# A change to a kernel

A Trainium2 kernel in raw Bass. Each change is traced through the code before it is run; then its result is given, and at the end why.

## The inputs

From the reference program:

~~~python
kernel_name = 'mk_metaformer_d4_conv_nchw512_r4_a529e8'
~~~

The reference program's inputs, by name, type and shape:

~~~text
x: float32 [4, 128, 16, 16]
L0_conv_w_top: float32 [16, 128, 1, 1]
L0_conv_b_top: float32 [16]
L0_conv_w_center: float32 [16, 128, 1, 1]
L0_conv_b_center: float32 [16]
L0_conv_w_bottom: float32 [128, 128, 3, 3]
L0_conv_b_bottom: float32 [128]
L0_conv_w_out: float32 [128, 128, 3, 3]
L0_conv_b_out: float32 [128]
L0_ffn_gate_w: float32 [1, 128, 8]
L0_ffn_experts: float32 [8, 128, 128]
L1_conv_K_w: float32 [49, 128]
L1_conv_K_b: float32 [49]
L1_conv_conv0_w: float32 [128, 128]
L1_conv_conv0_b: float32 [128]
L1_conv_ln_w: float32 [128, 7, 7]
L1_conv_ln_b: float32 [128, 7, 7]
L1_conv_conv1_w: float32 [128, 128]
L1_conv_conv1_b: float32 [128]
L1_ffn_Wg: float32 [128, 8]
L1_ffn_W1: float32 [8, 128, 512]
L1_ffn_W2: float32 [8, 512, 128]
L2_conv_w_offset: float32 [3, 1, 3]
L2_conv_w_deform: float32 [1, 1, 3]
L2_conv_b_deform: float32 [1]
L2_ffn_Wg: float32 [128, 8]
L2_ffn_W1: float32 [8, 128, 512]
L2_ffn_b1: float32 [8, 512]
L2_ffn_W2: float32 [8, 512, 128]
L2_ffn_b2: float32 [8, 128]
L3_conv_conv_w: float32 [128, 1, 1, 1]
L3_conv_scale: float32 [1]
L3_conv_wf: float32 [1]
L3_ffn_w1: float32 [8, 128, 256]
L3_ffn_b1: float32 [8, 256]
L3_ffn_w2: float32 [8, 256, 128]
L3_ffn_b2: float32 [8, 128]
L3_ffn_wg: float32 [128, 8]
L3_ffn_bg: float32 [8]
~~~

## The kernel

This version passes the check below. Parts that the changes do not touch are left out, as marked.

~~~python
from contextlib import ExitStack
import numpy as np
import concourse.bass as bass
from concourse import mybir
F32 = mybir.dt.float32
F32R = mybir.dt.float32r
BF16 = mybir.dt.bfloat16
ALU = mybir.AluOpType
ACT = mybir.ActivationFunctionType
AX = mybir.AxisListType
C = 128
B = 4
SIDE = 16
PIX = SIDE * SIDE
N = B * PIX
HALF = N // 2
TT = N // C
PAD = SIDE + 2
PAB = 16
E = 8
TOPK0 = N // B // E
KW = 7
KK = KW * KW
POOL_T = 5
TH = 0.01
SALIENCY_AREA = 56 * 56
BIG = 3.0e38
GRID = SIDE + KW // 2
FREQ = (GRID * GRID - 1) // 2
QF = -(-(1 + 3 * FREQ) // C)
PARAM = {}
# ... lines 32 to 38 left out
    PARAM[_name] = (sum(c for _, c in PARAM.values()), _cols)
PARAM_COLS = sum(c for _, c in PARAM.values())
CONST = {}
for _name, _cols in [("center", C), ("mean", C), ("eps6", 1), ("eps5", 1), ("ident", C), ("ones", C),
                     ("minus_i", 1), ("shift", 3 * C), ("base", 3 * C)]:
    CONST[_name] = (sum(c for _, c in CONST.values()), _cols)
NORM_CONSTS = CONST["ident"][0]
CONST_COLS = sum(c for _, c in CONST.values())
UNITS = 2 * E
MOE = [
    dict(layer=1, ln=3, q=4, act="Silu", router="Wg1", b1=None, b2=None),
    dict(layer=2, ln=5, q=4, act="Gelu", router="Wg2", b1="L2_b1", b2="L2_b2"),
    dict(layer=3, ln=7, q=2, act="Relu", router="wg3", b1="L3_b1", b2="L3_b2"),
]
START_CLOCK = 7
LAST_COLUMNS = (slice(0, HALF // 2), slice(HALF // 2, HALF))
LN_EPS = ["eps6", "eps5"] * 4
SIGNALS = [
    "x0_loaded", "x1_loaded", "params_loaded", "norm_consts_loaded", "consts_loaded", "wb_loaded", "wo_loaded", "we_loaded", "dft_loaded", "rows_stored", "scores0_in", "scores1_in",
    "moe1_loaded", "moe2_loaded", "moe3_loaded", "stored",
    "borders_zero", "quiet_zero", "wb_split", "wo_split", "we_split", "pool_step",
    "centered", "squared", "variance", "log_var", "rstd", "normed", "norm_hi", "norm_lo",
    "dve_step",
    "proj_done", "top_ready", "center_ready", "scores_done", "score_max", "max_turned", "max_diag", "max_spread",
    "neg_max", "exp_done", "exp_summed", "exp_recip",
    "bottom_done", "bottom_biased", "bottom_turned", "bottom_ready", "mixed", "mix_added", "mix_hi", "mix_lo",
    "out_conv_done", "x1_ready",
    "gates_done", "expert_out", "expert_kept", "sink_in", "sink_sum", "plan_turned", "plan_ready",
    "gate_ready", "gated", "gated_sum", "pool_gated", "pool_sum",
    "picked", "picked_turned", "combined", "combined_turned", "x2_ready",
    "keys_done", "key_max", "key_exp", "key_diag", "key_turned", "key_ready", "img_turned", "img_ready_act", "img_ready_dve",
    "filt_done", "filt_in", "filt0_done", "stat_in", "stat_sum", "filt_rstd_ln", "filt_rstd", "filt_act", "filt1_done", "filt1_ready",
    "img_freq", "img_freq_kept", "filt_freq", "freq_mult", "img_back", "x3_ready",
    "pooled_in", "offset_done", "pos_ready", "dist_done", "hat_ready", "deform_done", "deform_exp", "x5_ready",
    "alpha_in", "one_added", "sal_done", "sal_rectified", "sal_ready", "sal_sig", "x7_ready",
    "logits_done", "exp_in", "exp_out", "routed", "route_turned", "rows_ready",
    "w1_split", "w2_high", "w2_split", "hidden_sums", "hidden", "hidden_hi_act", "hidden_hi_dve", "hidden_lo", "part_sums", "scaled",
    "state_added", "last_sums", "last_scaled", "last_added",
]
def metaformer(nc, dram, out):
    ctx = ExitStack()
    with ctx:
        def sb(name, shape, dt=F32, scope=ctx):
            return scope.enter_context(nc.sbuf_tensor(name, shape, dt))
        s = {name: ctx.enter_context(nc.semaphore(name)) for name in SIGNALS}
        x = sb("x", [C, N])
        xn = sb("xn", [C, N])
        xh = sb("xh", [C, N], F32R)
        xl = sb("xl", [C, N], F32R)
        sq = sb("sq", [C, N])
        rstd = sb("rstd", [C, N])
        par = sb("par", [C, PARAM_COLS])
        cst = sb("cst", [C, CONST_COLS])
        quiet = sb("quiet", [C, 512], BF16)
        wa = sb("wa", [C, E, 1024])
        wb = sb("wb", [C, E, 1024])
        dft_x = sb("dft_x", [C, 2, QF * C])
        dft_k = sb("dft_k", [KK, QF * C])
        dft_o = sb("dft_o", [C, QF, PIX])
        shiftw = sb("shiftw", [C, 3, C])
        small = sb("small", [C, 1024])
        ps = ctx.enter_context(nc.psum_tensor("ps", [C, 8, 512], F32))
        with ExitStack() as scope:
            xp = sb("xp", [C, B, PAD, PAD], scope=scope)
            xph = sb("xph", [C, B, PAD, PAD], F32R, scope)
            xpl = sb("xpl", [C, B, PAD, PAD], F32R, scope)
            yp = sb("yp", [C, B, PAD, PAD], scope=scope)
            w33 = sb("w33", [C, 2, 9 * C], scope=scope)
            w33h = sb("w33h", [C, 2, 9 * C], F32R, scope)
            w33l = sb("w33l", [C, 2, 9 * C], F32R, scope)
            expo = sb("expo", [C, B, 2, PIX], scope=scope)
            bot = sb("bot", [C, N], scope=scope)
            bot_t = sb("bot_t", [C, TT, C], scope=scope)
            top = sb("top", [PAB, N], scope=scope)
            cen = sb("cen", [PAB, N], scope=scope)
            we = sb("we", [C, E * C], scope=scope)
            weh = sb("weh", [C, E * C], F32R, scope)
            wel = sb("wel", [C, E * C], F32R, scope)
        picked = bot[0:E, :]
        with ExitStack() as scope:
            img_t = sb("img_t", [C, TT, C], scope=scope)
            key_d = sb("key_d", [KK, B, KK], scope=scope)
            keye = sb("keye", [KK, N], scope=scope)
            key_t = sb("key_t", [C, TT, KK], scope=scope)
            filt = sb("filt", [C, 4, B, KK], scope=scope)
            filt_t = sb("filt_t", [KK, B * C], scope=scope)
            img_f = sb("img_f", [C, QF, B * C], scope=scope)
            prod_f = sb("prod_f", [C, QF, B * C], scope=scope)
        pos = img_f[:, 0:3, :].rearrange("p a (b c) -> p (a b) c", b=4)
        hat = prod_f[:, 0:3, :].rearrange("p a (b c) -> p (a b) c", b=4)
        spread = img_t[:, 0:4, :]
        fm = sq
        with ExitStack() as scope:
            hid = sb("hid", [C, 2, 4, 512], scope=scope)
            hidh = sb("hidh", [C, 2, 4, 512], F32R, scope)
            hidl = sb("hidl", [C, 2, 4, 512], F32R, scope)
            rows = sb("rows", [E, N], scope=scope)
            scores_all = sb("scores_all", [C, 2, N], scope=scope)
            wst_h = sb("wst_h", [C, 2, 1024], F32R, scope)
            wst_l = sb("wst_l", [C, 2, 1024], F32R, scope)
        parts = rstd
        at = [0]
        def piece(cols, rows=C):
            at[0] += cols
            assert at[0] <= 1024
            return small[0:rows, at[0] - cols:at[0]]
        mx, mx4, mxd, nmx, es, rs = piece(4), piece(1, B), piece(4, B), piece(4), piece(4), piece(4)
        plan, r8, r8b, top8 = piece(64), piece(8), piece(8), piece(8, E)
        pick_w, cnt = piece(64), piece(8)
        kmx, kbias, kes, krs = [piece(4, KK) for _ in range(4)]
        st = piece(4)
        pool4, wpool, gate4 = piece(4), piece(12), piece(4)
        lg, lg2, ew, oh1, oh2, wgt, rem, tops, pair, m8 = [piece(64) for _ in range(9)] + [piece(8)]
        neg_wf, neg_b = piece(1), piece(1)
        gate, share = oh1, oh2
        def p(name, rows=C):
            at0, cols = PARAM[name]
            return par[0:rows, at0:at0 + cols]
        def k(name, rows=C):
            at0, cols = CONST[name]
            return cst[0:rows, at0:at0 + cols]
        ident = k("ident")
        def half(t, h):
            return t[:, h * HALF:(h + 1) * HALF]
        def bank(n, rows=C, cols=512, first=0):
            return ps[0:rows, n, first:first + cols]
        def f32(t):
            return t.bitcast(F32)
        def tiles(t):
            return t.rearrange("p (t e) -> p t e", e=E)
        def over(t, n):
            return t.unsqueeze(2).to_broadcast([t.shape[0], t.shape[1], n])
        def again(t, n):
            return t.unsqueeze(1).to_broadcast([t.shape[0], n, t.shape[1]])
        def inside(t, b):
            return t[:, b, 1:1 + SIDE, 1:1 + SIDE]
        def x_ready(eng, version, h):
            if version == 0:
                eng.wait_ge(s[f"x{h}_loaded"], 16)
            elif version in (4, 6, 8):
                eng.wait_ge(s["state_added"], UNITS * (version // 2 - 1) - 1 + h)
            else:
                eng.wait_ge(s[f"x{version}_ready"], h + 1)
        def wait_count(eng, name, value):
            if not isinstance(value, int) or value > 0:
                eng.wait_ge(s[name], value)
        CHUNKS = [sum(MOE[j]["q"] for j in range(m)) * UNITS for m in range(3)]
        block = ctx.enter_context(nc.Block())
        @block.sync
        def _(sp):
            def load_scores(m, e, q):
                sp.dma_start(scores_all[:, q, :], dram["rows"][m, e:e + 1, :].to_broadcast([C, N])).then_inc(s[f"scores{q}_in"], 16)
            def spread_scores(m):
                sp.wait_ge(s["rows_ready"], 2 * m + 2)
                sp.dma_start(dram["rows"][m], rows[:]).then_inc(s["rows_stored"], 16)
                sp.wait_ge(s["rows_stored"], 16 * (m + 1))
                for q in range(2):
                    wait_count(sp, "scaled", UNITS * m + 2 * (q - 1))
                    load_scores(m, q, q)
                for i in range(E // 2 - 1):
                    for q in range(2):
                        sp.wait_ge(s["scaled"], i * 4 + (UNITS * m + 2 * (q + 1)))
                        load_scores(m, i * 2 + (q + 2), q)
            sp.dma_start(cst[:, 0:NORM_CONSTS], dram["consts"][:, 0:NORM_CONSTS]).then_inc(s["norm_consts_loaded"], 16)
# ... lines 203 to 216 left out
            spread_scores(0)
            sp.wait_ge(s["w2_split"], E)
            sp.dma_start(wa[:, :, 0:512], dram["moe3"]).then_inc(s["moe3_loaded"], 16)
            spread_scores(1)
# ... lines 221 to 227 left out
        def _(pool):
# ... lines 229 to 231 left out
            def split(hi, lo, src, done, n):
                pool.tensor_copy(hi, src).then_inc(s["pool_step"], 1)
                pool.wait_ge(s["pool_step"], n)
                pool.tensor_tensor(lo, src, f32(hi), ALU.subtract).then_inc(done, 1)
# ... lines 236 to 253 left out
            for m, spec in enumerate(MOE):
                src = wb if spec["layer"] == 2 else wa
                unit0 = UNITS * m
                if m == 0:
                    x_ready(pool, 2, 1)
                pool.wait_ge(s[f"moe{spec['layer']}_loaded"], 16)
                def split_half(e, q, first, done):
                    at0, at1 = first * spec["q"] * C, (first + 1) * spec["q"] * C
                    pool.tensor_copy(wst_h[:, q, at0:at1], src[:, e, at0:at1])
                    pool.drain()
                    pool.tensor_tensor(wst_l[:, q, at0:at1], src[:, e, at0:at1], f32(wst_h[:, q, at0:at1]),
                                       ALU.subtract).then_inc(s[done], 1)
                def split_first(e, q):
                    wait_count(pool, "hidden_sums", e * (2 * spec["q"]) + (CHUNKS[m] - 2 * spec["q"]))
                    split_half(e, q, 0, "w1_split")
                def split_second(e, q, high_by_act=False):
                    if high_by_act:
                        at0, at1 = spec["q"] * C, 2 * spec["q"] * C
                        pool.tensor_tensor(wst_l[:, q, at0:at1], src[:, e, at0:at1], f32(wst_h[:, q, at0:at1]),
                                           ALU.subtract).then_inc(s["w2_split"], 1)
                        return
                    wait_count(pool, "part_sums", e * 2 + (unit0 - 2))
                    split_half(e, q, 1, "w2_split")
                def add_parts(e, halves=(0, 1), high_by_act=False):
                    for h in halves:
                        if high_by_act and h == 1:
                            pool.wait_ge(s["w2_high"], e + 1)
                        pool.wait_ge(s["scaled"], e * 2 + (unit0 + h + 1))
                        pool.tensor_tensor(half(x, h), half(x, h), half(parts, h), ALU.add).then_inc(s["state_added"], 1)
                for q in range(2):
# ... lines 284 to 292 left out
        def _(pe):
            def mm3(o, wh, wl, xhi, xlo, start=True, stop=True):
                pe.matmul(o, wh, xhi, start=start, stop=False)
                pe.matmul(o, wl, xhi, start=False, stop=False)
                return pe.matmul(o, wh, xlo, start=False, stop=stop)
            def center(n, h):
                x_ready(pe, n, h)
                pe.matmul(bank(h), k("center"), half(x, h), start=True, stop=True).then_inc(s["centered"], 1)
            def variance(n, h):
                pe.wait_ge(s["squared"], 2 * n + h + 1)
                pe.matmul(bank(2 + h), k("mean"), half(sq, h), start=True, stop=True).then_inc(s["variance"], 1)
            def norm(n, halves=(0, 1)):
                for h in halves:
                    center(n, h)
                for h in halves:
                    variance(n, h)
            def keep_clock(n, b):
                for _ in range(n):
                    pe.matmul(bank(b), quiet[:, 0:C], quiet[:], start=True, stop=True)
# ... lines 312 to 334 left out
            def scores(b):
                pe.wait_ge(s["top_ready"], b // 2 + 1)
                pe.wait_ge(s["center_ready"], b // 2 + 1)
                if b == 0:
                    pe.wait_ge(s["top_ready"], 2)
                    pe.wait_ge(s["center_ready"], 2)
                for j in range(2):
                    last = pe.matmul(bank(b, cols=PIX, first=j * PIX), top[:, b * PIX + j * C:b * PIX + (j + 1) * C],
                                     cen[:, b * PIX:(b + 1) * PIX], start=True, stop=True)
                last.then_inc(s["scores_done"], 1)
            def turn_max():
                pe.wait_ge(s["consts_loaded"], 16)
                pe.wait_ge(s["score_max"], B)
                pe.transpose(bank(6, B, C), mx, ident).then_inc(s["max_turned"], 1)
            def spread_max():
                pe.wait_ge(s["max_diag"], 1)
                pe.matmul(bank(6, cols=B, first=256), k("ones", B), mxd, start=True, stop=True).then_inc(s["max_spread"], 1)
# ... lines 352 to 370 left out
            def gates(h):
                pe.wait_ge(s["normed"], 3 + h)
                if h == 0:
                    pe.wait_ge(s["x1_ready"], 1)
                for t in range(4 * h, 4 * h + 4):
                    last = pe.matmul(bank(4, cols=E, first=t * E), xn[:, t * C:(t + 1) * C], p("gate_w"), start=True, stop=True)
                return last
# ... lines 378 to 388 left out
            def expert_rows(n):
                t, g = divmod(n, 2)
                if n >= 4:
                    pe.wait_ge(s["expert_kept"], n - 3)
                o = bank(ring[n % 4])
                cols, ecols = slice(t * C, (t + 1) * C), slice(g * 512, (g + 1) * 512)
                pe.matmul(o, xh[:, cols], weh[:, ecols], start=True, stop=False)
                pe.matmul(o, xh[:, cols], wel[:, ecols], start=False, stop=False)
                pe.matmul(o, xl[:, cols], weh[:, ecols], start=False, stop=True).then_inc(s["expert_out"], 1)
# ... lines 398 to 433 left out
            def img_pieces(*numbers):
                for n in numbers:
                    q, j = divmod(n, 2)
                    if n == 8:
                        pe.wait_ge(s["img_freq_kept"], 1)
                    ins = pe.matmul(bank(q % 4), dft_x[:, j, q * C:(q + 1) * C],
                                    img_t.rearrange("p (b j) c -> p j b c", j=2)[:, j], start=(j == 0), stop=(j == 1))
                    if j == 1:
                        ins.then_inc(s["img_freq"], 1)
# ... lines 443 to 472 left out
            img_pieces(8, 9)
            pe.wait_ge(s["filt1_ready"], 1)
            fring = [5, 6, 7]
            def filt_freq(q):
                if q >= 3:
                    pe.wait_ge(s["freq_mult"], q - 2)
                pe.matmul(bank(fring[q % 3]), dft_k[:, q * C:(q + 1) * C], filt_t[:], start=True, stop=True).then_inc(s["filt_freq"], 1)
            filt_freq(0)
            filt_freq(1)
            pe.wait_ge(s["img_freq_kept"], QF)
            for q in range(QF):
                if q + 2 < QF:
                    filt_freq(q + 2)
                pe.wait_ge(s["freq_mult"], q + 1)
                for b in range(B):
                    last = pe.matmul(bank(b, cols=PIX), prod_f[:, q, b * C:(b + 1) * C], dft_o[:, q, :],
                                     start=(q == 0), stop=(q == QF - 1))
                    if q == QF - 1 and b % 2:
                        last.then_inc(s["img_back"], 1)
            def mixture(m):
                spec = MOE[m]
                q_n, n = spec["q"], spec["ln"]
                sets = 4 // q_n
                norm(n)
                keep_clock(5, 7)
                for h in range(2):
                    pe.wait_ge(s["normed"], 2 * n + h + 1)
                    for t in range(4 * h, 4 * h + 4):
                        last = pe.matmul(bank(4, cols=E, first=t * E), xn[:, t * C:(t + 1) * C], p(spec["router"]),
                                         start=True, stop=True)
                last.then_inc(s["logits_done"], 1)
                def front(e, h, q, peeled=False):
                    if h == 0:
                        pe.wait_ge(s["w1_split"], e + (E * m + 1))
                    for f in range(q_n):
                        if not peeled and (sets == 1 or not isinstance(e, int) or e > 0):
                            wait_count(pe, "hidden", e * (2 * q_n) + (CHUNKS[m] + q_n * (h - sets) + f + 1))
                        mm3(bank(h % sets * q_n + f), wst_h[:, q, f * C:(f + 1) * C], wst_l[:, q, f * C:(f + 1) * C],
                            half(xh, h), half(xl, h)).then_inc(s["hidden_sums"], 1)
                def back(e, h, q, columns=(slice(0, HALF),)):
                    wait_count(pe, "scaled", e * 2 + (UNITS * m + h - (3 if m else 1)))
                    if h == 0:
                        pe.wait_ge(s["w2_split"], e + (E * m + 1))
                    for cols in columns:
                        o = bank(6 - 2 * q + h)
                        if cols is not columns[-1]:
                            pe.wait_ge(s["scaled"], UNITS * (m + 1) - 3)
                            o = bank(6)
                        for f in range(q_n):
                            pe.wait_ge(s["hidden_lo"], e * (2 * q_n) + (CHUNKS[m] + q_n * h + f + 1))
                            first = (q_n + f) * C
                            last = mm3(o[:, cols], wst_h[:, q, first:first + C], wst_l[:, q, first:first + C],
                                       hidh[:, h, f, cols], hidl[:, h, f, cols], start=(f == 0), stop=(f == q_n - 1))
                        last.then_inc(s["part_sums" if cols is columns[-1] else "last_sums"], 1)
                def expert(e, q):
                    front(e, 1, q)
                    back(e, 0, q)
                    front(e + 1, 0, 1 - q)
                    back(e, 1, q)
                pe.wait_ge(s["norm_hi"], 4 + 2 * m + 1)
                pe.wait_ge(s["norm_lo"], 4 + 2 * m + 1)
                front(0, 0, 0, peeled=True)
                pe.wait_ge(s["norm_hi"], 4 + 2 * m + 2)
                pe.wait_ge(s["norm_lo"], 4 + 2 * m + 2)
                front(0, 1, 0)
                pe.wait_ge(s["routed"], m + 1)
                for t in range(TT):
                    last = pe.transpose(bank(4 + t // 4, E, C, t % 4 * C), wgt[:, t * E:(t + 1) * E], ident)
                    if t % 4 == 3:
                        last.then_inc(s["route_turned"], 1)
                back(0, 0, 0)
                front(1, 0, 1)
                pe.wait_ge(s["rows_ready"], 2 * m + 2)
                back(0, 1, 0)
                for i in range(E // 2 - 1):
                    for q in range(2):
                        expert(i * 2 + (1 + q), 1 - q)
                front(E - 1, 1, 1)
                back(E - 1, 0, 1)
                back(E - 1, 1, 1, LAST_COLUMNS)
            mixture(0)
            norm(4)
            keep_clock(10, 7)
            for b in range(B):
                if b % 2 == 0:
                    pe.wait_ge(s["pooled_in"], b // 2 + 1)
                    if b:
                        pe.wait_ge(s["normed"], 10)
                pe.matmul(bank(b if b in (0, 3) else 7 - b, cols=3 * C), spread[:, b, :], shiftw.rearrange("p k i -> p (k i)"),
                          start=True, stop=True).then_inc(s["offset_done"], 1)
            for b in range(B):
                keep_clock(3, 7)
                pe.wait_ge(s["hat_ready"], b + 1)
                for j in range(3):
                    last = pe.matmul(bank(2 - b // 2, cols=1, first=b), hat[:, 3 * b + j, :], wpool[:, 3 * b + j:3 * b + j + 1],
                                     start=(j == 0), stop=(j == 2))
                if b % 2:
                    last.then_inc(s["deform_done"], 1)
            keep_clock(3, 7)
            mixture(1)
            norm(6)
            keep_clock(10, 7)
            for b in range(B):
                if b == 2:
                    keep_clock(1, 7)
                if b % 2 == 0:
                    pe.wait_ge(s["alpha_in"], b // 2 + 1)
# ... lines 580 to 586 left out
        def _(act):
            def norm(n, split=None):
                if n == 0:
                    act.wait_ge(s["norm_consts_loaded"], 16)
                if n in (0, 4, 6):
                    act.preload_act_table_set("natural_log_exp_and_others")
                def square(h):
                    act.wait_ge(s["centered"], 2 * n + h + 1)
                    act.activation(half(sq, h), bank(h), ACT.Square).then_inc(s["squared"], 1)
                def inverse_root(h):
                    act.wait_ge(s["variance"], 2 * n + h + 1)
                    act.activation(half(rstd, h), bank(2 + h), ACT.Ln, bias=k(LN_EPS[n])).then_inc(s["log_var"], 1)
                    act.wait_ge(s["log_var"], 2 * n + h + 1)
                    act.activation(half(rstd, h), half(rstd, h), ACT.Exp, scale=-0.5).then_inc(s["rstd"], 1)
                def high_part(h):
                    if split is not None:
                        act.wait_ge(s["normed"], 2 * n + h + 1)
                        act.activation(half(xh, h), half(xn, h), ACT.Copy).then_inc(s["norm_hi"], 1)
                if n == 1:
                    for h in range(2):
                        square(h)
                        inverse_root(h)
                        high_part(h)
                else:
                    for work in (square, inverse_root, high_part):
                        for h in range(2):
                            work(h)
                            if n == 7 and work is square and h == 0:
                                act.preload_act_table_set("natural_log_exp_and_others")
            norm(0)
            for h in range(2):
                act.wait_ge(s["normed"], h + 1)
                act.activation(xph[:, 2 * h:2 * h + 2].rearrange("p b y x -> p (b y x)"),
                               xp[:, 2 * h:2 * h + 2].rearrange("p b y x -> p (b y x)"), ACT.Copy).then_inc(s["norm_hi"], 1)
            for h in range(2):
                act.wait_ge(s["proj_done"], 2 * h + 1)
                act.activation(half(top, h), bank(h, PAB), ACT.Identity, bias=p("b_top", PAB)).then_inc(s["top_ready"], 1)
            def bottom_bias(h):
                act.wait_ge(s["bottom_done"], h + 1)
                act.activation(half(bot, h), bank(4 + h), ACT.Identity, bias=p("b_bottom")).then_inc(s["bottom_biased"], 1)
            bottom_bias(0)
            for b in range(B):
                act.wait_ge(s["neg_max"], 1)
                act.activation(expo[:, b].rearrange("p j n -> p (j n)"), bank(b), ACT.Exp, bias=nmx[:, b:b + 1],
                               accum_out=es[:, b:b + 1]).then_inc(s["exp_done"], 1)
            bottom_bias(1)
            for h in range(2):
                act.wait_ge(s["mix_added"], 2 * h + 2)
                act.activation(xph[:, 2 * h:2 * h + 2].rearrange("p b y x -> p (b y x)"),
                               yp[:, 2 * h:2 * h + 2].rearrange("p b y x -> p (b y x)"), ACT.Copy).then_inc(s["mix_hi"], 1)
            norm(1, split=1)
            for n in range(2 * TT):
                act.wait_ge(s["expert_out"], n + 1)
                t, g = divmod(n, 2)
                act.activation(wb[:, t, g * 512:(g + 1) * 512], bank([0, 1, 6, 7][n % 4]), ACT.Copy).then_inc(s["expert_kept"], 1)
            act.wait_ge(s["expert_kept"], 2 * TT)
            act.wait_ge(s["gate_ready"], 1)
            for e in range(E):
                for t in range(POOL_T):
                    y = wb[:, t, e * C:(e + 1) * C]
                    last = act.activation(y, y, ACT.Copy, scale=gate[:, t * E + e:t * E + e + 1])
                last.then_inc(s["gated"], 1)
            norm(2)
            for b in range(B):
                if b % 2 == 0:
                    act.wait_ge(s["key_max"], b // 2 + 1)
                act.activation(keye[:, b * PIX:(b + 1) * PIX], bank(4 + b // 2, KK, PIX, b % 2 * PIX), ACT.Exp,
                               bias=kbias[:, b:b + 1], accum_out=kes[:, b:b + 1]).then_inc(s["key_exp"], 1)
                if b == 1:
                    act.wait_ge(s["img_turned"], 1)
                    act.activation(img_t[:, 0:4, :].rearrange("p t c -> p (t c)"), bank(6), ACT.Copy).then_inc(s["img_ready_act"], 1)
            for q in range(QF):
                act.wait_ge(s["img_freq"], q + 1)
                act.activation(img_f[:, q, :], bank(q % 4), ACT.Copy).then_inc(s["img_freq_kept"], 1)
                if q == 2:
                    act.wait_ge(s["stat_sum"], 2)
                    act.activation(st, bank(7, cols=B, first=B), ACT.Ln, bias=k("eps5"), scale=1.0 / (C * KK)).then_inc(s["filt_rstd_ln"], 1)
                    act.wait_ge(s["filt_rstd_ln"], 1)
                    act.activation(st, st, ACT.Exp, scale=-0.5).then_inc(s["filt_rstd"], 1)
            def mixture(m):
                spec = MOE[m]
                q_n, n = spec["q"], spec["ln"]
                func = {"Silu": ACT.Silu, "Gelu": ACT.Gelu, "Relu": ACT.Relu}[spec["act"]]
                norm(n, split=1)
                def route_exp():
                    act.wait_ge(s["exp_in"], m + 1)
                    act.activation(ew, lg2, ACT.Exp).then_inc(s["exp_out"], 1)
                if spec["act"] != "Relu":
                    route_exp()
                def hidden(e, h, after_first=None):
                    wait_count(act, "part_sums", e * 2 + (UNITS * m + h - 1))
                    for f in range(q_n):
                        chunk = e * (2 * q_n) + (CHUNKS[m] + q_n * h + f + 1)
                        act.wait_ge(s["hidden_sums"], chunk)
                        bias = 0.0
                        if spec["b1"]:
                            bias = p(spec["b1"])[:, e * q_n + f:e * q_n + f + 1]
                        act.activation(hid[:, h, f, :], bank(h % (4 // q_n) * q_n + f), func, bias=bias).then_inc(s["hidden"], 1)
                        if f == 0 and after_first:
                            after_first()
                        if f % 2 == 0:
                            act.wait_ge(s["hidden"], chunk)
                            act.activation(hidh[:, h, f, :], hid[:, h, f, :], ACT.Copy).then_inc(s["hidden_hi_act"], 1)
                hidden(0, 0, after_first=route_exp if spec["act"] == "Relu" else None)
                hidden(0, 1)
                if spec["layer"] == 3:
                    for h in range(2):
                        act.wait_ge(s["route_turned"], 2 * m + h + 1)
                        act.activation(half(rows, h), bank(4 + h, E), ACT.Copy).then_inc(s["rows_ready"], 1)
                def second_high(e, q):
                    at0, at1 = q_n * C, 2 * q_n * C
                    act.wait_ge(s["part_sums"], e * 2 + (UNITS * m - 2))
                    act.activation(wst_h[:, q, at0:at1], wa[:, e, at0:at1], ACT.Copy).then_inc(s["w2_high"], 1)
                for i in range(E // 2 - 1):
                    for q in range(2):
                        for h in range(2):
                            hidden(i * 2 + (1 + q), h)
                        if spec["layer"] == 3:
                            second_high(i * 2 + (2 + q), q)
                for h in range(2):
                    hidden(E - 1, h)
            mixture(0)
            norm(4)
            def gate_exp(h):
                act.wait_ge(s["deform_done"], h + 1)
                act.activation(gate4[:, 2 * h:2 * h + 2], bank(2 - h, cols=2, first=2 * h), ACT.Exp, bias=neg_b,
                               scale=-1.0).then_inc(s["deform_exp"], 1)
            for b in range(B):
                act.wait_ge(s["pos_ready"], b + 1)
                seg = pos[:, 3 * b:3 * b + 3, :].rearrange("p a c -> p (a c)")
                act.activation(seg, seg, ACT.Abs, bias=k("minus_i")).then_inc(s["dist_done"], 1)
                act.wait_ge(s["dist_done"], b + 1)
                act.activation(hat[:, 3 * b:3 * b + 3, :].rearrange("p a c -> p (a c)"), seg, ACT.Relu,
                               bias=1.0, scale=-1.0).then_inc(s["hat_ready"], 1)
                if b >= 2:
                    gate_exp(b - 2)
            mixture(1)
            norm(6)
            act.preload_act_table_set("sigmoid_and_others")
# ... lines 726 to 732 left out
        def _(dve):
            steps = [0]
            def step(ins):
                steps[0] += 1
                ins.then_inc(s["dve_step"], 1)
                dve.wait_ge(s["dve_step"], steps[0])
            def norm(n, split=None):
                for h in range(2):
                    norm_half(n, h)
                if split is not None:
                    for h in range(2):
                        norm_low(n, h, split)
            def norm_half(n, h):
                dve.wait_ge(s["rstd"], 2 * n + h + 1)
                if n == 0:
                    dve.wait_ge(s["borders_zero"], 1)
                    dve.tensor_tensor(xp[:, 2 * h:2 * h + 2, 1:1 + SIDE, 1:1 + SIDE],
                                      bank(h).rearrange("p (b y x) -> p b y x", b=2, y=SIDE),
                                      half(rstd, h).rearrange("p (b y x) -> p b y x", b=2, y=SIDE),
                                      ALU.mult).then_inc(s["normed"], 1)
                else:
                    dve.tensor_tensor(half(xn, h), bank(h), half(rstd, h), ALU.mult).then_inc(s["normed"], 1)
            def norm_low(n, h, split):
                dve.wait_ge(s["norm_hi"], split + h + 1)
                dve.wait_ge(s["normed"], 2 * n + h + 1)
                dve.tensor_tensor(half(xl, h), half(xn, h), f32(half(xh, h)), ALU.subtract).then_inc(s["norm_lo"], 1)
# ... lines 759 to 785 left out
            step(dve.tensor_scalar(neg_wf, p("wf"), -1.0, None, ALU.mult))
            step(dve.memset(pair, -BIG))
            step(dve.tensor_scalar(neg_b, p("b_deform"), -1.0, None, ALU.mult))
            for g in range(2):
# ... lines 790 to 871 left out
            dve.wait_ge(s["key_turned"], 1)
            dve.tensor_copy(key_t.rearrange("p t k -> p (t k)"), bank(4, cols=TT * KK)).then_inc(s["key_ready"], 1)
            dve.wait_ge(s["filt_done"], 1)
            f0, f1, f2, f3 = [filt[:, j] for j in range(4)]
            def flat(t):
                return t.rearrange("p b k -> p (b k)")
            dve.tensor_copy(flat(f0), bank(5, cols=B * KK)).then_inc(s["filt_in"], 1)
            dve.wait_ge(s["filt0_done"], 1)
            step(dve.tensor_scalar(flat(f1), bank(6, cols=B * KK), p("conv0_b"), None, ALU.add))
            dve.tensor_reduce(st, f1, AX.X, ALU.add).then_inc(s["stat_in"], 1)
            dve.wait_ge(s["stat_sum"], 1)
            step(dve.scalar_tensor_tensor(f1, over(bank(7, cols=B), KK), 1.0 / (C * KK), f1, ALU.mult, ALU.subtract))
            step(dve.tensor_tensor(f2, f1, f1, ALU.mult))
            dve.tensor_reduce(st, f2, AX.X, ALU.add).then_inc(s["stat_in"], 1)
            step(dve.scalar_tensor_tensor(f0, f1, -1.0, again(p("ln_w"), B), ALU.mult, ALU.mult))
            dve.wait_ge(s["filt_rstd"], 1)
            for b in range(B):
                last = dve.scalar_tensor_tensor(f1[:, b], f0[:, b], st[:, b:b + 1], p("ln_b"), ALU.mult, ALU.add)
            step(last)
            dve.tensor_scalar(flat(f3), flat(f1), 0.0, None, ALU.max).then_inc(s["filt_act"], 1)
            dve.wait_ge(s["filt1_done"], 1)
            dve.tensor_tensor(filt_t.rearrange("p (b c) -> p b c", b=B), bank(4, KK).rearrange("p (b c) -> p b c", b=B),
                              again(p("conv1_b", KK), B), ALU.add).then_inc(s["filt1_ready"], 1)
            for q in range(QF):
                dve.wait_ge(s["filt_freq"], q + 1)
                dve.wait_ge(s["img_freq_kept"], q + 1)
                dve.tensor_tensor(prod_f[:, q, :], bank([5, 6, 7][q % 3]), img_f[:, q, :], ALU.mult).then_inc(s["freq_mult"], 1)
            for h in range(2):
                dve.wait_ge(s["img_back"], h + 1)
                dve.tensor_tensor(half(x, h).rearrange("p (b n) -> p b n", b=2), ps[:, 2 * h:2 * h + 2, 0:PIX],
                                  half(x, h).rearrange("p (b n) -> p b n", b=2), ALU.add).then_inc(s["x3_ready"], 1)
            def mixture(m):
                spec = MOE[m]
                q_n, n = spec["q"], spec["ln"]
                def front(e, h, chunks=range(q_n)):
                    for f in chunks:
                        pair = e * q_n + (CHUNKS[m] // 2 + (q_n * h + f) // 2 + 1)
                        if f % 2 == 1:
                            dve.wait_ge(s["hidden"], e * (2 * q_n) + (CHUNKS[m] + q_n * h + f + 1))
                            dve.tensor_copy(hidh[:, h, f, :], hid[:, h, f, :]).then_inc(s["hidden_hi_dve"], 1)
                            dve.wait_ge(s["hidden_hi_dve"], pair)
                        else:
                            dve.wait_ge(s["hidden_hi_act"], pair)
                        dve.tensor_tensor(hidl[:, h, f, :], hid[:, h, f, :], f32(hidh[:, h, f, :]),
                                          ALU.subtract).then_inc(s["hidden_lo"], 1)
                norm(n, split=4 + 2 * m)
                dve.wait_ge(s["logits_done"], m + 1)
                if spec["layer"] == 3:
                    step(dve.tensor_tensor(tiles(lg), tiles(bank(4, cols=64)), again(p("bg3"), TT), ALU.add))
                else:
                    step(dve.tensor_copy(lg, bank(4, cols=64)))
                def largest():
                    for t in range(TT):
                        last = dve.max(tops[:, t * E:(t + 1) * E], lg[:, t * E:(t + 1) * E])
                        if t < TT - 1:
                            last.then_inc(s["dve_step"], 1)
                            steps[0] += 1
                    step(last)
                if spec["layer"] == 2:
                    step(dve.tensor_reduce(m8, tiles(lg), AX.X, ALU.max))
                else:
                    largest()
                first = m8 if spec["layer"] == 2 else tiles(tops)[:, :, 0]
                dve.tensor_tensor(tiles(lg2), tiles(lg), over(first, E), ALU.subtract).then_inc(s["exp_in"], 1)
                if spec["layer"] == 2:
                    dve.wait_ge(s["exp_out"], m + 1)
                    step(dve.tensor_reduce(r8, tiles(ew), AX.X, ALU.add))
                    step(dve.reciprocal(r8b, r8))
                    step(dve.tensor_tensor(tiles(lg), tiles(ew), over(r8b, E), ALU.mult))
                    largest()
                step(dve.tensor_copy(tiles(pair)[:, :, 0:2], tiles(tops)[:, :, 0:2]))
                for t in range(TT):
                    last = dve.match_replace(oh1[:, t * E:(t + 1) * E], pair[:, t * E:(t + 1) * E], lg[:, t * E:(t + 1) * E], BIG)
                    if t < TT - 1:
                        last.then_inc(s["dve_step"], 1)
                        steps[0] += 1
                step(last)
                dve.wait_ge(s["exp_out"], m + 1)
                values = lg if spec["layer"] == 2 else ew
                step(dve.scalar_tensor_tensor(wgt, oh1, BIG, values, ALU.is_equal, ALU.mult))
                step(dve.tensor_reduce(r8, tiles(wgt), AX.X, ALU.add))
                if spec["layer"] == 2:
                    step(dve.tensor_scalar(r8, r8, 1e-6, None, ALU.add))
                step(dve.reciprocal(r8b, r8))
                dve.tensor_tensor(tiles(wgt), tiles(wgt), over(r8b, E), ALU.mult).then_inc(s["routed"], 1)
                front(0, 0, range(q_n // 2))
                if spec["layer"] != 3:
                    for h in range(2):
                        dve.wait_ge(s["route_turned"], 2 * m + h + 1)
                        dve.tensor_copy(half(rows, h), bank(4 + h, E)).then_inc(s["rows_ready"], 1)
                front(0, 0, range(q_n // 2, q_n))
                def back(e, h, q, loads):
                    score = scores_all[:, q, :]
                    unit = e * 2 + (UNITS * m + h + 1)
                    dve.wait_ge(s["part_sums"], unit)
                    dve.wait_ge(s[f"scores{q}_in"], loads)
                    wait_count(dve, "state_added", e * 2 + (UNITS * m + h - 1))
                    if spec["b2"]:
                        dve.scalar_tensor_tensor(half(parts, h), bank(6 - 2 * q + h), p(spec["b2"])[:, e:e + 1], half(score, h),
                                                 ALU.add, ALU.mult).then_inc(s["scaled"], 1)
                    else:
                        dve.tensor_tensor(half(parts, h), bank(6 - 2 * q + h), half(score, h), ALU.mult).then_inc(s["scaled"], 1)
                def expert(e, q, loads):
                    front(e, 1)
                    back(e, 0, q, loads)
                    front(e + 1, 0)
                    back(e, 1, q, loads)
                loads0 = 16 * (E // 2 * m + 1)
                front(0, 1)
                front(1, 0)
                back(0, 0, 0, loads0)
                back(0, 1, 0, loads0)
                for i in range(E // 2 - 1):
                    expert(i * 2 + 1, 1, i * 16 + loads0)
                    expert(i * 2 + 2, 0, i * 16 + (loads0 + 16))
                loads = 16 * (E // 2) * (m + 1)
                front(E - 1, 1)
                back(E - 1, 0, 1, loads)
                dve.wait_ge(s["state_added"], UNITS * (m + 1) - 2)
                dve.wait_ge(s["scaled"], UNITS * (m + 1) - 1)
                dve.tensor_tensor(half(x, 0), half(x, 0), half(parts, 0), ALU.add).then_inc(s["state_added"], 1)
                for cols in LAST_COLUMNS:
                    last = cols is LAST_COLUMNS[-1]
                    if last:
                        dve.wait_ge(s["part_sums"], UNITS * (m + 1))
                    else:
                        dve.wait_ge(s["last_sums"], m + 1)
                    sums, part = bank(5 if last else 6)[:, cols], half(parts, 1)[:, cols]
                    weight, state = half(scores_all[:, 1, :], 1)[:, cols], half(x, 1)[:, cols]
                    if spec["b2"]:
                        ins = dve.scalar_tensor_tensor(part, sums, p(spec["b2"])[:, E - 1:E], weight, ALU.add, ALU.mult)
                    else:
                        ins = dve.tensor_tensor(part, sums, weight, ALU.mult)
                    if last:
                        ins.then_inc(s["scaled"], 1)
                        dve.wait_ge(s["scaled"], UNITS * (m + 1))
                        dve.wait_ge(s["last_added"], m + 1)
                    else:
                        ins.then_inc(s["last_scaled"], 1)
                        dve.wait_ge(s["last_scaled"], m + 1)
                    dve.tensor_tensor(state, state, part, ALU.add).then_inc(s["state_added" if last else "last_added"], 1)
            def norm_and_pool(n, h):
                norm_half(n, h)
                dve.wait_ge(s["normed"], 2 * n + h + 1)
                step(dve.tensor_reduce(pool4[:, 2 * h:2 * h + 2], half(xn, h).rearrange("p (b n) -> p b n", b=2), AX.X, ALU.add))
                return pool4[:, 2 * h:2 * h + 2], spread[:, 2 * h:2 * h + 2, :]
# ... lines 1018 to 1024 left out
            for b in range(B):
                dve.wait_ge(s["offset_done"], b + 1)
                seg = pos[:, 3 * b:3 * b + 3, :].rearrange("p a c -> p (a c)")
                step(dve.tensor_tensor(seg, bank(b if b in (0, 3) else 7 - b, cols=3 * C), k("base"), ALU.add))
                dve.tensor_scalar(seg, seg, 0.0, C - 1.0, ALU.max, ALU.min).then_inc(s["pos_ready"], 1)
            for h in range(2):
# ... lines 1031 to 1051 left out
def constants():
# ... lines 1053 to 1071 left out
    def rows(first, a, b, c):
        n = first.shape[0]
        return np.concatenate([first, a, b, c, np.zeros((n, pad))], 1)
    to_x = rows(np.ones((PIX, 1)), ar + ai, ar, ai)
    to_k = rows(np.ones((KK, 1)), br, bi - br, br + bi)
    re, im = 2 * ar, 2 * ai
    back = rows(np.ones((PIX, 1)), re + im, im, -re).T / GRID ** 2
    f32 = np.float32
    return {
        "consts": packed,
        "dft_x": np.ascontiguousarray(to_x.reshape(2, C, QF * C).transpose(1, 0, 2)).astype(f32),
        "dft_k": np.ascontiguousarray(to_k).astype(f32),
        "dft_o": np.ascontiguousarray(back.reshape(QF, C, PIX).transpose(1, 0, 2)).astype(f32),
    }
def laid_out(a):
    def col(v, rows=C):
        m = np.zeros((C, v.shape[-1] if v.ndim > 1 else 1), np.float32)
        m[:v.shape[0]] = v.reshape(v.shape[0], -1)
        return m
    def every(v):
        v = np.asarray(v).reshape(1, -1)
        return np.broadcast_to(v, (C, v.shape[1]))
# ... lines 1094 to 1108 left out
    def experts(w1, w2, q):
        return np.concatenate([w1.transpose(1, 0, 2), w2.reshape(E, q, C, C).transpose(2, 0, 1, 3).reshape(C, E, q * C)], 2)
# ... lines 1111 to 1120 left out
def kernel(**inputs):
# ... lines 1122 to 1126 left out
    for name, v in given.items():
        v = np.ascontiguousarray(v)
        arrays[f"in_{name}"] = v
        dram[name] = nc.dram_tensor(f"in_{name}", v.shape, mybir.dt.from_np(v.dtype), kind="ExternalInput").ap()
    dram["rows"] = nc.dram_tensor("rows_scratch", (len(MOE), E, N), F32, kind="Internal").ap()
    out = nc.dram_tensor("out_0", (B, C, PIX), F32, kind="ExternalOutput").ap()
# ... lines 1133 to 1136 left out
~~~

## The check

Each version is built for the chip and then run in the instruction-level simulator with its race detector on. The run must end, and the outputs must be finite and agree with the reference within bounds. A version can fail by a data race, a semaphore race, a deadlock, NaN or inf, wrong values, a read of memory that it has not written, or a refusal by the build. The simulator fills memory that was never written with NaN and refuses most reads of bytes that still belong to an earlier tile.

## Change 1, to the kernel above

~~~diff
--- before.py
+++ after.py
@@ -72,7 +72,7 @@
     "pooled_in", "offset_done", "pos_ready", "dist_done", "hat_ready", "deform_done", "deform_exp", "x5_ready",
     "alpha_in", "one_added", "sal_done", "sal_rectified", "sal_ready", "sal_sig", "x7_ready",
     "logits_done", "exp_in", "exp_out", "routed", "route_turned", "rows_ready",
-    "w1_split", "w2_high", "w2_split", "hidden_sums", "hidden", "hidden_hi_act", "hidden_hi_dve", "hidden_lo", "part_sums", "scaled",
+    "w1_split", "w2_high", "w2_split", "hidden_sums", "hidden", "hidden_hi_act", "hidden_lo", "part_sums", "scaled",
     "state_added", "last_sums", "last_scaled", "last_added",
 ]
 def metaformer(nc, dram, out):
@@ -129,7 +129,6 @@
         spread = img_t[:, 0:4, :]
         fm = sq
         with ExitStack() as scope:
-            hid = sb("hid", [C, 2, 4, 512], scope=scope)
             hidh = sb("hidh", [C, 2, 4, 512], F32R, scope)
             hidl = sb("hidl", [C, 2, 4, 512], F32R, scope)
             rows = sb("rows", [E, N], scope=scope)
@@ -506,7 +505,7 @@
                         pe.wait_ge(s["w1_split"], e + (E * m + 1))
                     for f in range(q_n):
                         if not peeled and (sets == 1 or not isinstance(e, int) or e > 0):
-                            wait_count(pe, "hidden", e * (2 * q_n) + (CHUNKS[m] + q_n * (h - sets) + f + 1))
+                            wait_count(pe, "hidden_lo", e * (2 * q_n) + (CHUNKS[m] + q_n * (h - sets) + f + 1))
                         mm3(bank(h % sets * q_n + f), wst_h[:, q, f * C:(f + 1) * C], wst_l[:, q, f * C:(f + 1) * C],
                             half(xh, h), half(xl, h)).then_inc(s["hidden_sums"], 1)
                 def back(e, h, q, columns=(slice(0, HALF),)):
@@ -681,12 +680,11 @@
                         bias = 0.0
                         if spec["b1"]:
                             bias = p(spec["b1"])[:, e * q_n + f:e * q_n + f + 1]
-                        act.activation(hid[:, h, f, :], bank(h % (4 // q_n) * q_n + f), func, bias=bias).then_inc(s["hidden"], 1)
+                        sums = bank(h % (4 // q_n) * q_n + f)
+                        act.activation(hidh[:, h, f, :], sums, func, bias=bias).then_inc(s["hidden_hi_act"], 1)
+                        act.activation(sums, sums, func, bias=bias).then_inc(s["hidden"], 1)
                         if f == 0 and after_first:
                             after_first()
-                        if f % 2 == 0:
-                            act.wait_ge(s["hidden"], chunk)
-                            act.activation(hidh[:, h, f, :], hid[:, h, f, :], ACT.Copy).then_inc(s["hidden_hi_act"], 1)
                 hidden(0, 0, after_first=route_exp if spec["act"] == "Relu" else None)
                 hidden(0, 1)
                 if spec["layer"] == 3:
@@ -905,14 +903,10 @@
                 q_n, n = spec["q"], spec["ln"]
                 def front(e, h, chunks=range(q_n)):
                     for f in chunks:
-                        pair = e * q_n + (CHUNKS[m] // 2 + (q_n * h + f) // 2 + 1)
-                        if f % 2 == 1:
-                            dve.wait_ge(s["hidden"], e * (2 * q_n) + (CHUNKS[m] + q_n * h + f + 1))
-                            dve.tensor_copy(hidh[:, h, f, :], hid[:, h, f, :]).then_inc(s["hidden_hi_dve"], 1)
-                            dve.wait_ge(s["hidden_hi_dve"], pair)
-                        else:
-                            dve.wait_ge(s["hidden_hi_act"], pair)
-                        dve.tensor_tensor(hidl[:, h, f, :], hid[:, h, f, :], f32(hidh[:, h, f, :]),
+                        chunk = e * (2 * q_n) + (CHUNKS[m] + q_n * h + f + 1)
+                        dve.wait_ge(s["hidden_hi_act"], chunk)
+                        dve.wait_ge(s["hidden"], chunk)
+                        dve.tensor_tensor(hidl[:, h, f, :], bank(h % (4 // q_n) * q_n + f), f32(hidh[:, h, f, :]),
                                           ALU.subtract).then_inc(s["hidden_lo"], 1)
                 norm(n, split=4 + 2 * m)
                 dve.wait_ge(s["logits_done"], m + 1)
~~~

### Trace

1. The hunks, in order.
 - SIGNALS: the semaphore `hidden_hi_dve` goes.
 - SBUF: `hid` [C, 2, 4, 512] goes; `hidh` and `hidl` stay.
 - PE `front`: the wait before refilling a hidden bank moves from `hidden` to `hidden_lo`, with the same target expression.
 - ACT `hidden`: `func` runs twice. It goes from `bank(h % (4 // q_n) * q_n + f)` into `hidh` (incrementing `hidden_hi_act`), then from that bank in place (incrementing `hidden`). The `Copy` for even f, and its wait, go.
 - DVE `front`: the odd-f copy goes. Both ACT semaphores are awaited at `chunk`, then the subtract reads the PSUM bank and `hidh`.

2. Names. Is `hid` or `hidden_hi_dve` still used in a printed line? ACT and DVE now name `hidh`, `hidl`, `sums` and `bank(...)` only. The printed users of both names are in the diff, so neither is left dangling. Removing `hid` cannot raise the SBUF total, so no space sum is needed.

3. Operands. The in-place activation writes fp32 into PSUM, and the Trainium skill's PSUM page allows ScalarE 4-byte writes there. The subtract has one PSUM tensor input (the bank) and one SBUF input (`f32(hidh)`), so the limit of one PSUM input per VectorE instruction is kept. `hidh` is F32R and was already an activation output in the earlier `Copy`. All operands are 128 partitions by 512 columns, one full bank. Nothing here is illegal.

4. Counts of `hidden_hi_act`. It used to rise for even f only, `q_n // 2` times per (e, h). Now it rises `q_n` times, as `hidden` does. The DVE target for m = 0, e = 0, h = 0, f = 0 is 0*8 + (0 + 0 + 0 + 1) = 1, and for f = 3 it is 4. At e = 3, h = 1, f = 2 it is 24 + 4 + 3 = 31, which is 3*8 + 4 + 2 earlier chunks plus this one. The last of m = 0 is e = 7, h = 1, f = 3: 56 + 4 + 4 = 64 = `CHUNKS[1]`. ACT walks e, h, f in the same order, so the counts agree.

5. ACT order on a bank. The first activation reads bank f and the second reads and writes it, with no wait between them. Can the write overtake the first read? The skill describes the ScalarE queue as strict FIFO and pipelined per element. The second instruction likely writes an element only after the same element has gone through the first instruction's stream, though strict FIFO alone does not show it. The second reads what PE wrote, not a result of the first, so there is no read-after-write on one engine needing a semaphore. The DVE waits for `hidden`, which the second instruction posts, before reading the bank, and for `hidden_hi_act` before reading `hidh`. No stale read follows.

6. Bank reuse. PE writes bank f again only after `hidden_lo` at the preceding use's chunk, and that increment sits on the DVE subtract which read the bank. For m = 0, front(0, 1) f = 0 waits for 0*8 + (0 + 4*(1 - 1) + 0 + 1) = 1, the subtract of chunk 1. The memory side is ordered. ACT may work on bank f + 1 while DVE reads bank f; those are different banks. The question left is whether that later wait can always be met.

7. PE at the start of mixture(0), with q_n = 4 and sets = 4 // 4 = 1. `front(0, 0, 0, peeled=True)` has no bank wait and fills banks 0 to 3, giving `hidden_sums` = 4. Then `front(0, 1, 0)` runs with `peeled` False, and `sets == 1` makes the condition true. Its waits on `hidden_lo` are 1, 2, 3 and 4 for f = 0 to 3. Only after all four come these lines:
 - `pe.wait_ge(s["routed"], m + 1)`
 - `pe.transpose(bank(4 + t // 4, E, C, t % 4 * C), ...)`
 - `last.then_inc(s["route_turned"], 1)`

8. DVE at the same place. After `routed` it issues `front(0, 0, range(q_n // 2))`, that is f = 0 and 1. Chunk 1 needs `hidden_hi_act` >= 1 and `hidden` >= 1, and chunk 2 needs both at 2. ACT can supply them: `route_exp` needs `exp_in`, which DVE has posted, and `hidden(0, 0)` needs `hidden_sums` 1 to 4, which the peeled front gives. So `hidden_lo` reaches 2.
 The layer is 1, so `if spec["layer"] != 3` holds and the next DVE line is `dve.wait_ge(s["route_turned"], 2 * m + h + 1)`, with target 1. The remaining half, `front(0, 0, range(q_n // 2, q_n))`, which would bring `hidden_lo` to 3 and 4, stands after that block.

9. Do the two waits close on each other? PE passes f = 0 and f = 1 of front(0, 1) with `hidden_lo` = 2, then stops at f = 2 with `hidden_lo` >= 3. The third increment belongs to the DVE subtract behind the `route_turned` >= 1 wait. The first `route_turned` increment belongs to the PE transpose of t = 3, behind the whole of front(0, 1). In m = 0 the printed code has no other producer of either semaphore, and no earlier mixture has left counts. PE waits for DVE and DVE waits for PE, for ever.

10. Why the version before ran here: PE waited on `hidden` >= 3, an ACT increment. ACT does not wait for DVE inside hidden(0, 0) once the routing exp is done, so it reached 4 and let PE on to the transposes. The new wait makes PE depend on DVE's position in program order, and DVE splits the first four chunks around the rows copy. The cycle depends on no timing.

11. Does another engine break the cycle? ACT after hidden(0, 0) proceeds to hidden(0, 1), where `wait_count(act, "part_sums", 0)` is skipped. It processes the two chunks PE filled (`hidden_sums` 5 and 6) and then waits for 7. Pool waits for part sums or `scaled`, and sync waits for `rows_ready` >= 2, a DVE increment behind the same wait. None of them posts `route_turned` or `hidden_lo`.

12. Later places, briefly. In mixture(1), also q = 4 and of layer 2, the same cycle would stand: DVE reaches `hidden_lo` = 66 and PE wants 67. In mixture(2), q = 2 and sets = 2, so front(0, 1) has e = 0 and no wait, and layer 3 lets ACT copy the rows; it would not lock at that place. Steady state in m = 0: PE's front(e + 1, 0) wants the hidden_lo of (e, 1). DVE issues front(e, 1) first and its earlier back needs part sums that PE has already produced, so no further cycle is seen.

13. `hidh` reuse. ACT now writes odd f too. Before overwriting half h it waits for `part_sums` at e*2 + h - 1, the end of back(e - 1, h), PE's last reader of those columns. For e = 1, h = 0 the target is 1, which back(0, 0, 0) posts. DVE's earlier read of `hidh` precedes the `hidden_lo` that back waits for. This closes.

14. Weighing. Operands, counts, bank order and `hidh` reuse hold. The one fault is the cycle in mixture(0): PE at `hidden_lo` >= 3 against DVE at `route_turned` >= 1, certain on every schedule. The remaining doubt is whether the race detector objects first to the unsynchronised pair of ACT accesses to one bank, which step 5 finds likely ordered. The forecast is a deadlock in the first expert mixture.

Verdict before the run: it deadlocks (chance of passing: 2 in 100).

### Result

The version deadlocked.

~~~text
DeadlockException: Deadlock detected!
simulate(): machine quiescent with 40 timeline(s) still parked — deadlock:
  core 0 I-171: parked on SemWait { wait: SyncWait { sync_type: semaphore, id: 219, ant_name: Some("hidden_sums"), wait_mode: sem_ge_imm, wait_value: Some(8), wait_reg: None }, receive_overhead_ns: 35 }
  core 0 I-2676: parked on SemWait { wait: SyncWait { sync_type: semaphore, id: 219, ant_name: Some("hidden_sums"), wait_mode: sem_ge_imm, wait_value: Some(7), wait_reg: None }, receive_overhead_ns: 8 }
  core 0 I-3658: parked on SemWait { wait: SyncWait { sync_type: semaphore, id: 214, ant_name: Some("route_turned"), wait_mode: sem_ge_imm, wait_value: Some(1), wait_reg: None }, receive_overhead_ns: 7 }
  core 0 I-67: parked on SemWait { wait: SyncWait { sync_type: semaphore, id: 215, ant_name: Some("rows_ready"), wait_mode: sem_ge_imm, wait_value: Some(2), wait_reg: None }, receive_overhead_ns: 0 }
[cut]
~~~

## Trying a fix

Step 9 found this cycle: I-3658 is DVE parked at `route_turned` >= 1, and I-2676 is ACT parked at `hidden_sums` >= 7, which PE cannot post while it waits for `hidden_lo` >= 3. All four subtracts must precede the rows copy, in mixture(1) as well.

~~~diff
--- before.py
+++ after.py
@@ -949,10 +949,9 @@
                 step(dve.reciprocal(r8b, r8))
                 dve.tensor_tensor(tiles(wgt), tiles(wgt), over(r8b, E), ALU.mult).then_inc(s["routed"], 1)
-                front(0, 0, range(q_n // 2))
+                front(0, 0)
                 if spec["layer"] != 3:
                     for h in range(2):
                         dve.wait_ge(s["route_turned"], 2 * m + h + 1)
                         dve.tensor_copy(half(rows, h), bank(4 + h, E)).then_inc(s["rows_ready"], 1)
-                front(0, 0, range(q_n // 2, q_n))
                 def back(e, h, q, loads):
                     score = scores_all[:, q, :]
~~~

The four chunks of the peeled front need nothing from the transposes, so `hidden_lo` reaches 4, PE finishes front(0, 1) and posts `route_turned`. Increment totals stay the same, and later fronts find their subtracts ahead of the backs that need them. The new risk is what the deadlock hid in part: with `hid` gone, `hidh`, `hidl`, `rows`, `scores_all`, `wst_h` and `wst_l` sit lower over earlier scopes. The sizes show only finished tensors there, so passing is likely. Chance of passing: 88 in 100.

The patched version passed the check.

The run confirms that the cycle is gone from mixture(0) and mixture(1) and that the values hold; the patched version was not run on a chip. The patch cures the fault, giving up the rows copy's head start on chunks 3 and 4. "must precede the rows copy" is too strong: moving PE's transposes before front(0, 1) would also break the cycle. "only finished tensors there" partly guesses at left-out lines, which hold the uses of `picked`.

## Why change 1 failed

The rule comes from the code: an engine runs its stream in order, so two waits whose increments each sit behind the other never end. Before the change these lines were protected because PE waited on `hidden`, which ACT posts without DVE's later chunks, so the split DVE calls did no harm. A chip would hang too: the code fixes the cycle, and the Trainium skill's page on debugging hangs names unsatisfiable semaphore waits as a cause.

The trace in hindsight. The forecast was right. Steps 7 to 9 decided it.

Step 11 is false in "Pool waits for part sums or `scaled`". `split_first` waits on `hidden_sums` at `e * (2 * spec["q"]) + (CHUNKS[m] - 2 * spec["q"])`, which is 8 for e = 2 in m = 0. The message's I-171, parked at 8, is likely that wait. The step's conclusion stands, since Pool posts neither semaphore of the cycle.

The failing run agrees with step 11's ACT wait for 7 and sync's wait for `rows_ready` >= 2, and shows no race report ahead of the deadlock. Step 12's mixture(1) cycle was not reached in that run; the patched version lacks it, because both mixtures come from the same `mixture` code. Its pass also settles the doubt of step 14: the race detector does not object to ACT's two accesses to one bank.

To carry over. When a wait is moved from one engine's semaphore to a later one posted by another engine, list what that engine waits for before each needed increment, and check that none of it is posted behind the moved wait, directly or through the waits of other engines. Run the first trip, where a call split around another wait can supply only part of the count.
